# A change to a kernel

A Trainium2 kernel in raw Bass. Each change is traced through the code before it is run; then its result is given, and at the end why.

## The inputs

The reference program's inputs, by name, type and shape:

~~~text
x: float32 [32, 112, 256]
ctx_1024: float32 [32, 375, 256]
mask_1xSxS2_ff0: float32 [1, 112, 375]
g_xattn: float32 [1]
g_ffn: float32 [1]
L0_xattn_kernel_q: float32 [1, 1, 256, 256]
L0_xattn_kernel_k: float32 [1, 1, 256, 256]
L0_xattn_kernel_v: float32 [1, 1, 256, 256]
L0_xattn_bias_q: float32 [256]
L0_xattn_bias_k: float32 [256]
L0_xattn_bias_v: float32 [256]
L0_ffn_q_w: float32 [256, 256]
L0_ffn_q_b: float32 [256]
L0_ffn_k_w: float32 [256, 128]
L0_ffn_k_b: float32 [128]
L0_ffn_v_w: float32 [256, 128]
L0_ffn_v_b: float32 [128]
L0_ffn_o_w: float32 [256, 256]
L0_ffn_o_b: float32 [256]
L0_ffn_router_w: float32 [256, 8]
L0_ffn_router_b: float32 [8]
L0_ffn_w1: float32 [8, 256, 512]
L0_ffn_b1: float32 [8, 512]
L0_ffn_w2: float32 [8, 512, 256]
L0_ffn_b2: float32 [8, 256]
~~~

## The kernel

This version passes the check below. Parts that the changes do not touch are left out, as marked.

~~~python
from contextlib import ExitStack
import concourse.bass as bass
from concourse import mybir
ALU = mybir.AluOpType
ACT = mybir.ActivationFunctionType
AX = mybir.AxisListType
F32 = mybir.dt.float32
BF16 = mybir.dt.bfloat16
U32 = mybir.dt.uint32
I32 = mybir.dt.int32
B, S, D = 32, 112, 256
S2 = 375
KP, KC = 125, 3
DC = D // 128
H, KPH = 16, 8
LAT = H * KPH
STRIPS, SH = 4, 4
E, F = 8, 512
FC = F // 128
T = B * S
TILE = 128
# ... lines 22 to 24 left out
ROW = D + 4
EPS = 1e-5
C_ID = 0
# ... lines 28 to 31 left out
C_P = C_BASE + E
C_TOK = C_P + 1
C_J = C_TOK + B
C_K = C_J + NT
C_N = C_K + T // TILE
# ... lines 37 to 51 left out
def flamingo_block(nc, A, out):
    with ExitStack() as ctx:
# ... lines 54 to 57 left out
        def sem(name):
            return ctx.enter_context(nc.semaphore(name))
        rows_d = nc.dram_tensor("rows_d", (E * CAP, ROW), F32, kind="Internal").ap()
        y_d = nc.dram_tensor("y_d", (2 * T, D), F32, kind="Internal").ap()
        con = sb("con", [128, C_N])
# ... lines 63 to 67 left out
        bk = sb("bk", [128, DC])
# ... lines 69 to 76 left out
        ow = sb("ow", [128, D])
        ob = sb("ob", [128, DC])
        ob_row = sb("ob_row", [S, D])
        rw = sb("rw", [128, DC, E])
        rb = sb("rb", [S, E])
# ... lines 82 to 88 left out
        tri = sb("tri", [S, 128], BF16)
        one = sb("one", [S, 128], BF16)
        eps = sb("eps", [S, 1])
        half = sb("half", [S, 1])
        ident = con[:, C_ID:C_ID + 128]
        desc = con[0:S, C_DESC:C_DESC + E]
        xb = sb("xb", [S, B, D])
        ctx_in = sb("ctx_in", [KP, 2, KC, D])
        ctxT = sb("ctxT", [128, 2, DC, S2])
        kpT = sb("kpT", [128, 2, DC, S2])
        vp_all = sb("vp", [128, 2, KC, D])
        vp = vp_all[0:KP, :, :, :]
        xn = sb("xn", [S, 2, D])
        xnT = sb("xnT", [128, 2, DC, S])
        qpT = sb("qpT", [128, 2, DC, S])
        lgT = sb("lgT", [KP, 2, KC, S])
        att = sb("att", [S, 2, D])
        stats = sb("stats", [S, 2, 6])
        mv = sb("mv", [S, 2, 2])
        vare = sb("vare", [S, 2, 1])
        rstd = sb("rstd", [S, 2, 1])
# ... lines 110 to 113 left out
        hs = sb("hs", [S, 2, D])
        hsT = sb("hsT", [128, 2, DC, S])
        qx = sb("qx", [128, 2, SH, S])
        kT = sb("kT", [128, 2, S])
        vx = sb("vx", [S, 2, H, KPH + 1])
        mx = sb("mx", [S, 2, H])
        pT_all = sb("pT", [128, 2, H, S])
        probs = pT_all[0:S, 0, :, :]
        pT = pT_all[0:S, 1, :, :]
# ... lines 123 to 129 left out
        rden = sb("rden", [S, 2, H])
        ao = sb("ao", [S, 2, H, KPH])
        aoT = sb("aoT", [128, 2, S])
        mlaT = sb("mlaT", [128, 2, DC, S])
        row = sb("row", [S, 2, ROW])
        lg = sb("lg", [S, 2, E])
# ... lines 136 to 145 left out
        oh1 = sb("oh1", [S, 2, E])
        oh2 = sb("oh2", [S, 2, E])
# ... lines 148 to 150 left out
        oh = sb("oh", [S, 2, E], BF16)
        place = sb("place", [S, 2, E])
        pick1 = sb("pick1", [S, 2, E])
        pick2 = sb("pick2", [S, 2, E])
        slotf = sb("slotf", [S, 2, 2])
        slots = sb("slots", [S, 2, 2], U32)
        run = sb("run", [128, 2, E])
# ... lines 158 to 194 left out
        yin = [ctxT[0:S, :, :, :].rearrange("p a b c -> p (a b c)"), kpT[0:S, :, :, :].rearrange("p a b c -> p (a b c)")]
        pa = pb("pa", [128, 2, 512])
        ps = pb("ps", [128, 2, 512])
        pt = pb("pt", [128, 2, 512])
        pm = [pb("pm0", [128, 512]), pb("pm1", [128, 512])]
        s_con = sem("s_con")
        s_w = sem("s_w")
        s_xin = [sem("s_xin0"), sem("s_xin1")]
        s_ctx = [sem("s_ctx0"), sem("s_ctx1")]
        s_setup = sem("s_setup")
        s_bv = sem("s_bv")
        s_tanh = sem("s_tanh")
# ... lines 207 to 214 stand in the diff
        s_kpT = sem("s_kpT")
        s_vpa = sem("s_vpa")
        s_vpb = sem("s_vpb")
        s_vp_a = sem("s_vp_a")
        s_vp_b = sem("s_vp_b")
# ... lines 220 to 222 left out
        s_rstd = sem("s_rstd")
        s_xn = sem("s_xn")
# ... lines 225 to 227 left out
        s_qpT = sem("s_qpT")
        s_sc = sem("s_sc")
        s_lgT = sem("s_lgT")
        s_out = sem("s_out")
        s_att = sem("s_att")
# ... lines 233 to 239 left out
        s_hsT = sem("s_hsT")
        s_hsT_sb = sem("s_hsT_sb")
# ... lines 242 to 244 left out
        s_vx = sem("s_vx")
        s_s0 = sem("s_s0")
        s_s1 = sem("s_s1")
        s_max0 = sem("s_max0")
        s_max1 = sem("s_max1")
        s_sub0 = sem("s_sub0")
        s_sub1 = sem("s_sub1")
        s_T0 = sem("s_T0")
        s_T1 = sem("s_T1")
        s_pT0 = sem("s_pT0")
        s_pT1 = sem("s_pT1")
        s_exp0 = sem("s_exp0")
        s_exp1 = sem("s_exp1")
        s_av = sem("s_av")
        s_rden = sem("s_rden")
        s_ao = sem("s_ao")
        s_aoT = sem("s_aoT")
        s_aoT_sb = sem("s_aoT_sb")
        s_mla = sem("s_mla")
        s_mlaT = sem("s_mlaT")
        s_row = sem("s_row")
        s_tok = sem("s_tok")
        s_rt = sem("s_rt")
        s_lg = sem("s_lg")
# ... lines 269 to 284 left out
        s_oh = sem("s_oh")
        s_prefix = sem("s_prefix")
        s_run = sem("s_run")
        s_place = sem("s_place")
        s_pick = sem("s_pick")
        s_slotf = sem("s_slotf")
        s_slots = sem("s_slots")
        s_scat = [sem("s_scat0"), sem("s_scat1")]
# ... lines 293 to 329 left out
        s_ysum = sem("s_ysum")
        s_out_d = sem("s_out_d")
        s_started = sem("s_started")
        def pos(n):
            return max(n, 0) if isinstance(n, int) else n
# ... lines 335 to 340 stand in the diff
                return lambda lag: 0 <= i - lag < B
            lo, hi = LAST + 2, B - 2
            for i in range(-1, lo):
                iteration(i, i % 2, live(i))
            with eng.Fori(lo, hi - 1, 2) as i:
                iteration(i, 0, lambda lag: True)
                iteration(i + 1, 1, lambda lag: True)
            for i in range(hi, B + LAST):
# ... lines 349 to 360 left out
        def _(sp):
            nc.sync.dma_start(con[:], A["con"]).then_inc(s_con, 16)
            loads = [
                (wk, A["wk"].rearrange("(c p) n -> p c n", p=128)), (wv, A["wv"].rearrange("(c p) n -> p c n", p=128)),
                (wq, A["wq"].rearrange("(c p) n -> p c n", p=128)),
                (bk, A["bk"]), (bq, A["bq"]), (gates, A["gates"]), (maskT, A["maskT"]),
# ... lines 367 to 369 left out
                (fq_b, A["q_b"]), (fk_b, A["k_b"]), (fv_b, A["v_b"]), (ow, A["o_w"][0:LAT, :]), (ob, A["ob"]),
                (ob_row, A["o_b"].partition_broadcast(S)), (rw, A["router_w"].rearrange("(c p) n -> p c n", p=128)),
                (rb, A["router_b"].partition_broadcast(S)),
# ... lines 373 to 392 left out
            for e in range(E):
                r = sp.value_load(zidx[0:1, e:e + 1], min_val=e * CAP, max_val=e * CAP + T)
                nc.sync.dma_start(rows_d[bass.ds(r, TILE), :], zrow[:]).then_inc(s_pad, 16)
            sp.wait_ge(s_table, 2)
            for u in range(2):
                sp.wait_ge(s_scat[u], 16 * B)
            sp.wait_ge(s_pad, 16 * E)
            def load_tile(t, u):
                if not (isinstance(t, int) and t < 4):
                    sp.wait_ge(s_xtT, t - 3)
                    sp.wait_ge(s_dst, t - 3)
                r = sp.value_load(table_r[0:1, t:t + 1] if isinstance(t, int) else table_r[0:1, bass.ds(t, 1)],
                                  min_val=0, max_val=(E - 1) * CAP + T)
                nc.sync.dma_start(xt[:, u, :], rows_d[bass.ds(r, TILE), :]).then_inc(s_xt[u], 16)
# ... lines 407 to 413 left out
            for g in range(B // 2):
                sp.wait_ge(s_ysum, pos(g - 1))
# ... lines 416 to 418 left out
            sp.wait_ge(s_out_d, 16 * (B // 2))
        @block.tensor
        def _(pe):
            mm = nc.tensor.matmul
            pe.wait_ge(s_bv, 8)
            pe.wait_ge(s_setup, SETUP)
            pe.wait_ge(s_con, 16)
            pe.wait_ge(s_w, 16 * N_LOADS)
# ... lines 427 to 441 stand in the diff
                                                   probs[:, 8 * half_ + h, :], ident[0:S, 0:S])
                    return last
                if live(3):
# ... lines 445 to 456 stand in the diff
                        pe.wait_ge(s_mlaT, b(4) + 1)
                        pe.wait_ge(s_row, b(4) + 1)
                    else:
                        pe.wait_ge(s_att, b(2) + 1)
                    for d in range(DC):
                        last = nc.tensor.transpose(pm[1][:, d * S:(d + 1) * S], hs[:, u(2), d * 128:(d + 1) * 128],
                                                   ident[0:S, 0:S])
                    last.then_inc(s_hsT, 1)
                def context_keys(m):
                    for d in range(DC):
                        last = mm(pa[:, m, 0:S2], wk[:, d, m * 128:(m + 1) * 128], ctxT[:, u(0), d, :],
# ... lines 468 to 480 stand in the diff
                        for d in range(DC):
                            mm(pm[0][:, o:o + S], w[:, d, :], hsT[:, u(2), d, :], start=d == 0, stop=d == DC - 1)
                    for d in range(DC):
                        last = mm(pm[0][0:S, 2 * S:2 * S + LAT], hsT[:, u(2), d, :], fv[:, d, :],
                                  start=d == 0, stop=d == DC - 1)
                    last.then_inc(s_qkv, 1)
                if live(3):
                    pe.wait_ge(s_exp1, b(3) + 1)
                    pe.wait_ge(s_pT0, b(3) + 1)
# ... lines 490 to 517 stand in the diff
                        pe.wait_ge(s_vx, b(2) + 1)
                    else:
                        pe.wait_ge(s_qpT, pos(i))
                    for m in range(DC):
                        for d in range(DC):
                            last = mm(pm[0][:, m * S:(m + 1) * S], wq[:, d, m * 128:(m + 1) * 128], xnT[:, u(0), d, :],
                                      start=d == 0, stop=d == DC - 1)
                    last.then_inc(s_qp, 1)
                if live(1):
                    pe.wait_ge(s_kpT, b(1) + 1)
                    pe.wait_ge(s_qpT, b(1) + 1)
# ... lines 529 to 570 stand in the diff
                        mm(o, one[0:32, 0:KP], bv_sum2[:], start=True, stop=False)
                        for d in range(DC):
                            last = mm(o, ctxT[:, u(0), d, c * KP:(c + 1) * KP], wv[:, d, :],
                                      start=False, stop=d == DC - 1)
                    return last
# ... lines 576 to 604 stand in the diff
            pe.wait_ge(s_run, B)
            def expert(t):
                return pe.value_load(table_e[0:1, t:t + 1] if isinstance(t, int) else table_e[0:1, bass.ds(t, 1)],
                                     min_val=0, max_val=E - 1)
            def tiles(t, par, live):
                v, v1 = par % 2, (par + 1) % 2
                if live(t):
                    e = expert(t)
                    pe.wait_ge(s_xtT_sb, t + 1)
                    pe.wait_ge(s_hb, pos(t - 1))
                    for d in range(DC):
                        last = mm(pa[:, v, :], xtT[:, v, d, :], w1[:, bass.ds(e, 1), d, :].rearrange("p o f -> p (o f)"),
                                  start=d == 0, stop=d == DC - 1)
                    last.then_inc(s_h1, 1)
                if live(t + 1):
                    q1 = (par + 1) % 4
                    pe.wait_ge(s_xt[q1], 4 * (t + 1 - q1) + 16)
                    pe.wait_ge(s_xtT_sb, pos(t))
                    for d in range(DC):
                        last = nc.tensor.transpose(pm[v1][:, d * TILE:(d + 1) * TILE],
                                                   xt[:, q1, d * 128:(d + 1) * 128], ident)
                    last.then_inc(s_xtT, 1)
                if live(t - 2):
                    e2 = expert(t - 2)
                    pe.wait_ge(s_hT_sb, pos(t - 1))
                    pe.wait_ge(s_yb, pos(t - 3))
                    for f in range(FC):
                        last = mm(pt[:, v, 0:D], hT[:, v, f, :], w2[:, bass.ds(e2, 1), f, :].rearrange("p o f -> p (o f)"),
                                  start=f == 0, stop=f == FC - 1)
                    last.then_inc(s_h2, 1)
                if live(t - 1):
                    pe.wait_ge(s_hg, pos(t))
                    pe.wait_ge(s_hT_sb, pos(t - 2))
                    for f in range(FC):
                        last = nc.tensor.transpose(ps[:, v1, f * TILE:(f + 1) * TILE], hg[:, v1, f * 128:(f + 1) * 128],
                                                   ident)
                    last.then_inc(s_hT, 1)
            tile_pipeline(pe, tiles)
        @block.scalar
        def _(act):
            a = nc.scalar.activation
            act.wait_ge(s_w, 16 * N_LOADS)
            a(tanh_g[:], gates[:], ACT.Tanh).then_inc(s_tanh, 1)
            act.wait_ge(s_setup, SETUP)
            def iteration(i, par, live):
                u = lambda lag: (par - lag) % 2
# ... lines 651 to 657 stand in the diff
                    nc.scalar.dma_start(b1[:].rearrange("p e f -> p (e f)"), A["b1"].partition_broadcast(128)).then_inc(s_experts, 16)
                    nc.scalar.dma_start(b2[:].rearrange("p e f -> p (e f)"), A["b2"].partition_broadcast(128)).then_inc(s_experts, 16)
                if live(3):
                    act.wait_ge(s_T0, b(3) + 1)
                    act.wait_ge(s_av, pos(b(3)))
# ... lines 663 to 674 stand in the diff
                    act.wait_ge(s_qx, b(2) + 1)
                    a(vx[:, u(2), :, 0:KPH], pm[0][0:S, 2 * S:2 * S + LAT].rearrange("p (h d) -> p h d", h=H),
                      ACT.Copy).then_inc(s_vx, 1)
                if live(3):
                    act.wait_ge(s_T1, b(3) + 1)
                    a(pT[:, 8:16, :].rearrange("p (g j) s -> p g (j s)", g=2), pt[0:S, :, 0:SH * S], ACT.Copy)\
                        .then_inc(s_pT1, 1)
                if live(0):
                    act.wait_ge(s_kpb, i + 1)
                    a(kpT[:, u(0), 1, :], pa[:, 1, 0:S2], ACT.Relu, bias=bk[:, 1:2]).then_inc(s_kpT, 1)
                    act.wait_ge(s_qp, i + 1)
                    for m in range(DC):
                        last = a(qpT[:, u(0), m, :], pm[0][:, m * S:(m + 1) * S], ACT.Relu, bias=bq16[:, m:m + 1],
                                 scale=float(D) ** -0.5)
                    last.then_inc(s_qpT, 1)
# ... lines 690 to 717 stand in the diff
                if live(t):
                    act.wait_ge(s_hb, t + 1)
                    act.wait_ge(s_hT, pos(t - 1))
                    a(hg[:, v, :], hb[:, v, :], ACT.Gelu).then_inc(s_hg, 1)
                if live(t - 1):
                    act.wait_ge(s_hT, pos(t))
                    act.wait_ge(s_h2, pos(t - 2))
                    a(hT[:, v1, :, :].rearrange("p f s -> p (f s)"), ps[:, v1, :], ACT.Copy).then_inc(s_hT_sb, 1)
            tile_pipeline(act, tiles)
            for g in range(B // 2):
                act.wait_ge(s_ysum, g + 1)
                nc.scalar.dma_start(out[2 * g:2 * g + 2].rearrange("b p n -> p b n"), xb[:, 2 * g:2 * g + 2, :])\
                    .then_inc(s_out_d, 16)
        @block.vector
        def _(dve):
            v = nc.vector
            v.memset(vx[:], 1.0).then_inc(s_setup, 1)
            v.memset(one[:], 1.0).then_inc(s_setup, 1)
# ... lines 736 to 740 left out
            v.tensor_copy(tri[:], con[0:S, C_TRI:C_TRI + 128]).then_inc(s_setup, 1)
            v.tensor_copy(run[:, 1, :], con[:, C_BASE:C_BASE + E]).then_inc(s_setup, 1)
            dve.wait_ge(s_w, 16 * N_LOADS)
            v.tensor_copy(fq[:].rearrange("p c (h k) -> p c h k", h=H),
                          fq_raw.rearrange("p c (h k) -> p c h k", k=D // H)[:, :, :, 0:KPH]).then_inc(s_setup, 1)
            v.tensor_scalar(bq16[:], bq[:], float(D) ** -0.5, None, ALU.mult).then_inc(s_setup, 1)
            v.tensor_copy(bv_parts[0], bv).then_inc(s_bv, 1)
            dve.wait_ge(s_bv, 1)
            v.tensor_tensor(bv_rest[0], bv, bv_parts[0], ALU.subtract).then_inc(s_bv, 1)
            v.tensor_scalar(bv_sum[0], bv_parts[0], con[0:32, 0:1], None, ALU.mult).then_inc(s_bv, 1)
# ... lines 751 to 753 left out
            v.tensor_tensor(bv_rest[1], bv_rest[0], bv_parts[1], ALU.subtract).then_inc(s_bv, 1)
            v.scalar_tensor_tensor(out=bv_sum[1], in0=bv_parts[1], scalar=con[0:32, 1:2], in1=bv_sum[0],
                                   op0=ALU.mult, op1=ALU.add).then_inc(s_bv, 1)
# ... lines 757 to 759 left out
            v.scalar_tensor_tensor(out=bv_sum[2], in0=bv_parts[2], scalar=con[0:32, 2:3], in1=bv_sum[1],
                                   op0=ALU.mult, op1=ALU.add).then_inc(s_bv, 1)
            dve.wait_ge(s_tanh, 1)
            v.tensor_scalar(moe_g[:], tanh_g[:, 1:2], 0.3, None, ALU.mult).then_inc(s_moeg, 1)
            dve.wait_ge(s_setup, SETUP - 1)
            dve.wait_ge(s_moeg, 1)
            v.memset(zrow[:, D + 1:D + 2], float(2 * T)).then_inc(s_setup, 1)
            def at(t, b):
                return t[:, b:b + 1, :] if isinstance(b, int) else t[:, bass.ds(b, 1), :]
            def flat(ap):
                return ap.rearrange("p o n -> p (o n)")
# ... lines 771 to 788 stand in the diff
                    dve.wait_ge(s_rz, b(4) + 1)
                    v.tensor_scalar(pr[:, w, :], pe_[:, w, :], rz[:, w, :], None, ALU.mult).then_inc(s_pr, 1)
                    dve.wait_ge(s_pr, b(4) + 1)
                    v.tensor_reduce(m1[:, w, :], pr[:, w, :], AX.X, ALU.max).then_inc(s_m1, 1)
                    dve.wait_ge(s_m1, b(4) + 1)
                    v.scalar_tensor_tensor(out=k1[:, w, :], in0=pr[:, w, :], scalar=m1[:, w, :], in1=desc,
                                               op0=ALU.is_equal, op1=ALU.mult).then_inc(s_k1, 1)
                    dve.wait_ge(s_k1, b(4) + 1)
                    v.tensor_reduce(row[:, w, D:D + 1], k1[:, w, :], AX.X, ALU.max).then_inc(s_x1, 1)
                if live(2):
                    dve.wait_ge(s_qkv, b(2) + 1)
                    dve.wait_ge(s_kT, b(2) + 1)
                    v.scalar_tensor_tensor(
                        out=qx[:, u(2), :, :], in0=pm[0][:, 0:S].unsqueeze(1).broadcast_to([128, SH, S]),
                        scalar=fq_b[:, 0:1], in1=con[:, C_SELQ:C_SELQ + SH].unsqueeze(2).broadcast_to([128, SH, S]),
                        op0=ALU.add, op1=ALU.mult).then_inc(s_qx, 1)
                if live(4):
                    dve.wait_ge(s_x1, b(4) + 1)
                    v.tensor_scalar(oh1[:, w, :], desc, row[:, w, D:D + 1], None, ALU.is_equal).then_inc(s_oh1, 1)
                if live(0):
                    dve.wait_ge(s_xnT, i + 1)
                    v.tensor_copy(xnT[:, u(0), :, :].rearrange("p c s -> p (c s)"), pm[1][:, 0:DC * S]).then_inc(s_xnT_sb, 1)
                if live(4):
                    dve.wait_ge(s_oh1, b(4) + 1)
                    v.scalar_tensor_tensor(out=pr2[:, w, :], in0=oh1[:, w, :], scalar=-2.0, in1=pr[:, w, :],
                                               op0=ALU.mult, op1=ALU.add).then_inc(s_pr2, 1)
                    dve.wait_ge(s_pr2, b(4) + 1)
                    v.tensor_reduce(m2[:, w, :], pr2[:, w, :], AX.X, ALU.max).then_inc(s_m2, 1)
                    dve.wait_ge(s_m2, b(4) + 1)
                    v.scalar_tensor_tensor(out=k2[:, w, :], in0=pr2[:, w, :], scalar=m2[:, w, :], in1=desc,
                                               op0=ALU.is_equal, op1=ALU.mult).then_inc(s_k2, 1)
                    dve.wait_ge(s_k2, b(4) + 1)
                    v.tensor_reduce(xo2[:, w, :], k2[:, w, :], AX.X, ALU.max).then_inc(s_x2e, 1)
                if live(2):
                    dve.wait_ge(s_s0, b(2) + 1)
                    v.tensor_reduce(mx[:, u(2), 0:8], ps[0:S, :, 0:SH * S].rearrange("p g (j t) -> p g j t", j=SH),
                                    AX.X, ALU.max).then_inc(s_max0, 1)
                    dve.wait_ge(s_max0, b(2) + 1)
                    dve.wait_ge(s_T0, pos(b(2)))
                    v.tensor_tensor(probs[:, 0:8, :].rearrange("p (g j) t -> p g j t", g=2),
                                    ps[0:S, :, 0:SH * S].rearrange("p g (j t) -> p g j t", j=SH),
                                    mx[:, u(2), 0:8].rearrange("p (g j) -> p g j", g=2).unsqueeze(3)
                                    .broadcast_to([S, 2, SH, S]), ALU.subtract).then_inc(s_sub0, 1)
                if live(1):
                    dve.wait_ge(s_sc, b(1) + 1)
                    v.scalar_tensor_tensor(out=lgT[:, u(1), :, :].rearrange("p c s -> p (c s)"),
                                               in0=pm[1][0:KP, 0:KC * S], scalar=0.0,
                                               in1=maskT[:].rearrange("p c s -> p (c s)"),
                                               op0=ALU.max, op1=ALU.add).then_inc(s_lgT, 1)
                if live(4):
                    dve.wait_ge(s_x2e, b(4) + 1)
                    v.tensor_scalar(oh2[:, w, :], desc, xo2[:, w, :], None, ALU.is_equal).then_inc(s_oh2, 1)
                    v.tensor_scalar(dsum[:, w, :], m1[:, w, :], m2[:, w, :], 1e-8, ALU.add, ALU.add).then_inc(s_dsum, 1)
                    dve.wait_ge(s_dsum, b(4) + 1)
                    v.reciprocal(rdsum[:, w, :], dsum[:, w, :]).then_inc(s_rdsum, 1)
                    dve.wait_ge(s_oh2, b(4) + 1)
                    v.tensor_tensor(oh[:, w, :], oh1[:, w, :], oh2[:, w, :], ALU.add).then_inc(s_oh, 1)
                    dve.wait_ge(s_rdsum, b(4) + 1)
                    v.tensor_scalar(row[:, w, D + 2:D + 3], m1[:, w, :], rdsum[:, w, :], moe_g[0:S, :], ALU.mult, ALU.mult)
                    v.tensor_scalar(row[:, w, D + 3:D + 4], m2[:, w, :], rdsum[:, w, :], moe_g[0:S, :],
                                        ALU.mult, ALU.mult).then_inc(s_meta, 1)
                if live(-1):
                    n0 = held(dve, 8 * (i + 1 - u(-1)) + 16)
                    dve.wait_ge(s_started, 1)
                    dve.wait_ge(s_xin[u(-1)], n0)
                    v.bn_stats(stats[:, u(-1), :], flat(at(xb, i + 1))).then_inc(s_stats, 1)
                    n0 = held(dve, i + 2)
# ... lines 856 to 892 stand in the diff
                                           in1=flat(at(xb, b(1))), op0=ALU.mult, op1=ALU.add).then_inc(s_x2, 1)
                    n0 = held(dve, b(1) + 1)
                    dve.wait_ge(s_started, 1)
                    dve.wait_ge(s_x2, n0)
                    v.bn_stats(stats2[:, u(1), :], flat(at(xb, b(1)))).then_inc(s_stats2, 1)
                    n0 = held(dve, b(1) + 1)
# ... lines 899 to 924 stand in the diff
            v.tensor_copy(zidx[:], end[0:1, :]).then_inc(s_zidx, 1)
            v.tensor_tensor(cnt[:], end, con[:, C_BASE:C_BASE + E], ALU.subtract).then_inc(s_cnt, 1)
            dve.wait_ge(s_cnt, 1)
            v.tensor_tensor(cnt_k, cnt[:].unsqueeze(2).broadcast_to([128, E, T // TILE]),
                                con[:, C_K:C_N].unsqueeze(1).broadcast_to([128, E, T // TILE]), ALU.is_gt).then_inc(s_cntk, 1)
            dve.wait_ge(s_cntk, 1)
            v.tensor_reduce(ntile[:], cnt_k, AX.X, ALU.add).then_inc(s_ntile, 1)
            dve.wait_ge(s_ntile, 1)
            v.tensor_tensor_scan(ends[:], ones8[:], ntile[:], 0.0, ALU.mult, ALU.add).then_inc(s_ends, 1)
            dve.wait_ge(s_ends, 1)
            J = con[:, C_J:C_J + NT]
            ends_b = ends[:].unsqueeze(1).broadcast_to([128, NT, E])
            v.tensor_tensor(ge, J.unsqueeze(2).broadcast_to([128, NT, E]), ends_b, ALU.is_ge).then_inc(s_ge, 1)
            dve.wait_ge(s_ge, 1)
            v.tensor_reduce(tile_e[:], ge, AX.X, ALU.add).then_inc(s_te, 1)
            v.tensor_tensor(gc, ge, ends_b, ALU.mult).then_inc(s_gc, 1)
            dve.wait_ge(s_gc, 1)
            v.tensor_reduce(tile_s[:], gc, AX.X, ALU.max).then_inc(s_ts, 1)
            dve.wait_ge(s_te, 1)
            v.tensor_scalar(tile_v[:], tile_e[:], float(E) - 0.5, None, ALU.is_lt).then_inc(s_tv, 1)
            dve.wait_ge(s_ts, 1)
            v.tensor_tensor(tile_k[:], J, tile_s[:], ALU.subtract).then_inc(s_tk, 1)
            dve.wait_ge(s_tv, 1)
            v.tensor_tensor(tile_ev[:], tile_e[:], tile_v[:], ALU.mult).then_inc(s_tev, 1)
            dve.wait_ge(s_tk, 1)
            dve.wait_ge(s_tev, 1)
            v.tensor_scalar(tile_er[:], tile_e[:], float(CAP), None, ALU.mult).then_inc(s_ter, 1)
            v.tensor_scalar(tile_d[:], tile_ev[:], -1.0, float(E), ALU.mult, ALU.add).then_inc(s_td, 1)
            v.tensor_copy(table_e[:], tile_ev[0:1, :]).then_inc(s_table, 1)
            dve.wait_ge(s_ter, 1)
            v.scalar_tensor_tensor(out=tile_r[:], in0=tile_k[:], scalar=float(TILE), in1=tile_er[:],
# ... lines 956 to 1075 left out
~~~

## The check

Each version is built for the chip and then run in the instruction-level simulator with its race detector on. The run must end, and the outputs must be finite and agree with the reference within bounds. A version can fail by a data race, a semaphore race, a deadlock, NaN or inf, wrong values, a read of memory that it has not written, or a refusal by the build. The simulator fills memory that was never written with NaN and refuses most reads of bytes that still belong to an earlier tile. The race detector takes semaphore waits and drains, with what follows from them, as order. Queue order serves between TensorE's matmuls and transposes, except in the row-tile case below; on another engine it does not order a compute instruction's write after an earlier compute instruction's read, whatever the distance. It also counts as data races, when nothing orders them, two engines on one PSUM bank and 32-partition quadrant, reads included; two matmuls from different row tiles of one tiling mode into one bank and quadrant; and two Pool instructions in which different Q7 cores both read or both write the same 16 partitions, the cores being counted from each operand's start partition. A wait on an engine's compute instruction covers its earlier compute instructions. Most reads of SBUF or PSUM bytes last written under another tensor's name are refused, padding included.

## Change 1, to the kernel above

~~~diff
--- before.py
+++ after.py
@@ -207,8 +207,7 @@
         s_moeg = sem("s_moeg")
         s_experts = sem("s_experts")
         s_ctxT = sem("s_ctxT")
-        s_ctxT_v = sem("s_ctxT_v")
-        s_ctxT_a = sem("s_ctxT_a")
+        s_ctxT_sb = sem("s_ctxT_sb")
         s_kpa = sem("s_kpa")
         s_kpb = sem("s_kpb")
         s_kpT0 = sem("s_kpT0")
@@ -335,6 +334,7 @@
         def held(eng, n):
             return n if isinstance(n, int) else eng.to_reg(n)
         LAST = 4
+        P_EXP = SH * S
         SETUP = 10
         def pipeline(eng, iteration):
             def live(i):
@@ -427,15 +427,6 @@
             def iteration(i, par, live):
                 u = lambda lag: (par - lag) % 2
                 b = lambda lag: i - lag
-                if live(0):
-                    pe.wait_ge(s_vp_b, pos(i))
-                    pe.wait_ge(s_vp_a, pos(i))
-                    pe.wait_ge(s_ctx[u(0)], 8 * (i - u(0) + 2))
-                    for d in range(DC):
-                        for c in range(KC):
-                            last = nc.tensor.transpose(pa[:, d, c * KP:(c + 1) * KP],
-                                                       ctx_in[:, u(0), c, d * 128:(d + 1) * 128], ident[0:KP, 0:KP])
-                    last.then_inc(s_ctxT, 1)
                 def keys_on_partitions(half_):
                     for h in range(8):
                         last = nc.tensor.transpose(pt[0:S, h // SH, (h % SH) * S:(h % SH + 1) * S],
@@ -445,12 +436,26 @@
                     pe.wait_ge(s_exp0, b(3) + 1)
                     pe.wait_ge(s_pT1, pos(b(3)))
                     keys_on_partitions(0).then_inc(s_T0, 1)
-                if live(4):
-                    pe.wait_ge(s_mlaT, b(4) + 1)
+                if live(0):
+                    pe.wait_ge(s_vp_b, pos(i))
+                    pe.wait_ge(s_vp_a, pos(i))
+                    pe.wait_ge(s_ctx[u(0)], 8 * (i - u(0) + 2))
+                    for d in range(DC):
+                        for c in range(KC):
+                            last = nc.tensor.transpose(pa[:, d, c * KP:(c + 1) * KP],
+                                                       ctx_in[:, u(0), c, d * 128:(d + 1) * 128], ident[0:KP, 0:KP])
+                    last.then_inc(s_ctxT, 1)
+                if live(4):
                     pe.wait_ge(s_aoT_sb, b(4) + 1)
-                    for d in range(DC):
-                        last = mm(pm[0][0:S, 0:E], mlaT[:, u(4), d, :], rw[:, d, :], start=d == 0, stop=d == DC - 1)
-                    last.then_inc(s_rt, 1)
+                    if live(2):
+                        pe.wait_ge(s_att, b(2) + 1)
+                    else:
+                        pe.wait_ge(s_lg, b(4))
+                    mm(pm[1][0:S, 0:D], aoT[:, u(4), :], ow[:, :], start=True, stop=True)
+                    for m in range(DC):
+                        last = mm(pm[1][:, D + m * S:D + (m + 1) * S], ow[:, m * 128:(m + 1) * 128], aoT[:, u(4), :],
+                                  start=True, stop=True)
+                    last.then_inc(s_mla, 1)
                 if live(2):
                     pe.wait_ge(s_hs, b(2) + 1)
                     if live(4):
@@ -468,13 +473,21 @@
                                   start=d == 0, stop=d == DC - 1)
                     return last
                 if live(0):
-                    pe.wait_ge(s_ctxT_v, i + 1)
-                    pe.wait_ge(s_ctxT_a, i + 1)
+                    pe.wait_ge(s_ctxT_sb, i + 1)
                     context_keys(0).then_inc(s_kpa, 1)
+                if live(4):
+                    pe.wait_ge(s_mlaT, b(4) + 1)
+                    if live(2):
+                        pe.wait_ge(s_hsT_sb, b(2) + 1)
+                    else:
+                        pe.wait_ge(s_row, b(4) + 1)
+                    for d in range(DC):
+                        last = mm(pm[1][0:S, 0:E], mlaT[:, u(4), d, :], rw[:, d, :], start=d == 0, stop=d == DC - 1)
+                    last.then_inc(s_rt, 1)
                 if live(2):
                     pe.wait_ge(s_hsT_sb, b(2) + 1)
                     if live(4):
-                        pe.wait_ge(s_lg, b(4) + 1)
+                        pe.wait_ge(s_aoT_sb, b(4) + 1)
                     else:
                         pe.wait_ge(s_qpT, pos(i))
                     for w, o in ((fq, 0), (fk, S)):
@@ -490,28 +503,32 @@
                     keys_on_partitions(1).then_inc(s_T1, 1)
                 if live(0):
                     pe.wait_ge(s_xn, i + 1)
-                    if live(2):
+                    if live(4):
+                        pe.wait_ge(s_lg, b(4) + 1)
+                    elif live(2):
                         pe.wait_ge(s_hsT_sb, b(2) + 1)
                     else:
                         pe.wait_ge(s_xnT_sb, pos(i))
+                        pe.wait_ge(s_att, pos(b(1)))
                     for d in range(DC):
                         last = nc.tensor.transpose(pm[1][:, d * S:(d + 1) * S], xn[:, u(0), d * 128:(d + 1) * 128],
                                                    ident[0:S, 0:S])
                     last.then_inc(s_xnT, 1)
-                if live(0):
                     context_keys(1).then_inc(s_kpb, 1)
-                def scores(half_):
-                    for k in range(2):
-                        st = slice(32 * (2 * half_ + k), 32 * (2 * half_ + k) + 32)
-                        for j in range(SH):
-                            last = mm(ps[0:S, k, j * S:(j + 1) * S], qx[st, u(2), j, :], kT[st, u(2), :],
-                                      start=True, stop=True)
-                    return last
+                def score(half_, n):
+                    k, j = n // SH, n % SH
+                    st = slice(32 * (2 * half_ + k), 32 * (2 * half_ + k) + 32)
+                    return mm(ps[0:S, k, j * S:(j + 1) * S], qx[st, u(2), j, :], kT[st, u(2), :],
+                              start=True, stop=True)
                 if live(2):
                     pe.wait_ge(s_qx, b(2) + 1)
                     pe.wait_ge(s_kT, b(2) + 1)
                     pe.wait_ge(s_sub1, pos(b(2)))
-                    scores(0).then_inc(s_s0, 1)
+                    if live(5):
+                        pe.wait_ge(s_run, b(5) + 1)
+                    for n in range(8):
+                        last = score(0, n)
+                    last.then_inc(s_s0, 1)
                 if live(0):
                     pe.wait_ge(s_xnT_sb, i + 1)
                     if live(2):
@@ -529,42 +546,12 @@
                     if live(0):
                         pe.wait_ge(s_xnT_sb, i + 1)
                     else:
-                        pe.wait_ge(s_hsT_sb, b(2) + 1)
+                        pe.wait_ge(s_lg, b(4) + 1)
                     for c in range(KC):
                         for d in range(DC):
                             last = mm(pm[1][0:KP, c * S:(c + 1) * S], kpT[:, u(1), d, c * KP:(c + 1) * KP],
                                       qpT[:, u(1), d, :], start=d == 0, stop=d == DC - 1)
                     last.then_inc(s_sc, 1)
-                if live(3):
-                    pe.wait_ge(s_pT1, b(3) + 1)
-                    if live(0):
-                        pe.wait_ge(s_qpT, i + 1)
-                    elif live(2):
-                        pe.wait_ge(s_vx, b(2) + 1)
-                    else:
-                        pe.wait_ge(s_lg, b(4) + 1)
-                    for h in range(H):
-                        last = mm(pm[0][0:S, h * (KPH + 1):(h + 1) * (KPH + 1)], pT[:, h, :], vx[:, u(3), h, :],
-                                  start=True, stop=True)
-                    last.then_inc(s_av, 1)
-                if live(2):
-                    pe.wait_ge(s_sub0, b(2) + 1)
-                    scores(1).then_inc(s_s1, 1)
-                if live(4):
-                    pe.wait_ge(s_oh, b(4) + 1)
-                    if live(3):
-                        pe.wait_ge(s_ao, b(3) + 1)
-                    else:
-                        pe.wait_ge(s_lg, b(4) + 1)
-                    mm(pm[0][:, 0:E], tri[:, :], oh[:, u(4), :], start=True, stop=True)
-                    mm(pm[0][:, E:2 * E], one[:, :], oh[:, u(4), :], start=True, stop=True).then_inc(s_prefix, 1)
-                if live(1):
-                    pe.wait_ge(s_lgT, b(1) + 1)
-                    pe.wait_ge(s_vp_a, b(1) + 1)
-                    pe.wait_ge(s_vp_b, b(1) + 1)
-                    for c in range(KC):
-                        last = mm(pm[1][0:S, 0:D], lgT[:, u(1), c, :], vp[:, u(1), c, :], start=c == 0, stop=c == KC - 1)
-                    last.then_inc(s_out, 1)
                 def values(cs):
                     for c in cs:
                         o = pa[0:KP, c // 2, (c % 2) * D:(c % 2 + 1) * D]
@@ -576,29 +563,57 @@
                 if live(0):
                     pe.wait_ge(s_kpT0, i + 1)
                     values((0, 1)).then_inc(s_vpa, 1)
+                def weighted(h):
+                    return mm(pm[0][0:S, h * (KPH + 1):(h + 1) * (KPH + 1)], pT[:, h, :], vx[:, u(3), h, :],
+                              start=True, stop=True)
                 if live(3):
-                    pe.wait_ge(s_ao, b(3) + 1)
-                    if live(4):
-                        pe.wait_ge(s_run, b(4) + 1)
-                    nc.tensor.transpose(pm[0][:, 0:S], ao[:, u(3), :, :].rearrange("p h d -> p (h d)"),
-                                        ident[0:S, 0:S]).then_inc(s_aoT, 1)
+                    pe.wait_ge(s_pT1, b(3) + 1)
+                    if live(0):
+                        pe.wait_ge(s_qpT, i + 1)
+                    elif live(2):
+                        pe.wait_ge(s_vx, b(2) + 1)
+                    else:
+                        pe.wait_ge(s_aoT_sb, b(4) + 1)
+                    for h in range(2):
+                        weighted(h)
+                if live(1):
+                    pe.wait_ge(s_lgT, b(1) + 1)
+                    pe.wait_ge(s_vp_a, b(1) + 1)
+                    pe.wait_ge(s_vp_b, b(1) + 1)
+                for c in range(KC):
+                    if live(1):
+                        last = mm(pm[1][0:S, 0:D], lgT[:, u(1), c, :], vp[:, u(1), c, :], start=c == 0, stop=c == KC - 1)
+                        if c == KC - 1:
+                            last.then_inc(s_out, 1)
+                    if live(3):
+                        for h in range(2 + 2 * c, 4 + 2 * c):
+                            weighted(h)
+                if live(2):
+                    pe.wait_ge(s_sub0, b(2) + 1)
+                for n in range(7):
+                    if live(2):
+                        score(1, n)
+                    if live(3):
+                        weighted(8 + n)
+                if live(4):
+                    pe.wait_ge(s_oh, b(4) + 1)
+                    if not live(2):
+                        pe.wait_ge(s_sub1, B)
+                        pe.wait_ge(s_run, b(4))
+                    mm(ps[:, 1, P_EXP:P_EXP + E], tri[:, :], oh[:, u(4), :], start=True, stop=True)
+                    mm(ps[:, 1, P_EXP + E:P_EXP + 2 * E], one[:, :], oh[:, u(4), :], start=True, stop=True)\
+                        .then_inc(s_prefix, 1)
+                if live(2):
+                    score(1, 7).then_inc(s_s1, 1)
+                if live(3):
+                    weighted(15).then_inc(s_av, 1)
                 if live(0):
                     pe.wait_ge(s_kpT, i + 1)
                     values((2,)).then_inc(s_vpb, 1)
                 if live(3):
-                    pe.wait_ge(s_aoT_sb, b(3) + 1)
-                    if live(1):
-                        pe.wait_ge(s_att, b(1) + 1)
-                    elif live(2):
-                        pe.wait_ge(s_hsT_sb, b(2) + 1)
-                    else:
-                        pe.wait_ge(s_mlaT, b(4) + 1)
-                        pe.wait_ge(s_row, b(4) + 1)
-                    mm(pm[1][0:S, 0:D], aoT[:, u(3), :], ow[:, :], start=True, stop=True)
-                    for m in range(DC):
-                        last = mm(pm[1][:, D + m * S:D + (m + 1) * S], ow[:, m * 128:(m + 1) * 128], aoT[:, u(3), :],
-                                  start=True, stop=True)
-                    last.then_inc(s_mla, 1)
+                    pe.wait_ge(s_ao, b(3) + 1)
+                    nc.tensor.transpose(pm[0][:, 0:S], ao[:, u(3), :, :].rearrange("p h d -> p (h d)"),
+                                        ident[0:S, 0:S]).then_inc(s_aoT, 1)
             pipeline(pe, iteration)
             pe.wait_ge(s_table, 2)
             pe.wait_ge(s_experts, 16 * 4)
@@ -651,7 +666,9 @@
                 b = lambda lag: i - lag
                 if live(0):
                     act.wait_ge(s_ctxT, i + 1)
-                    a(ctxT[:, u(0), 1, :], pa[:, 1, 0:S2], ACT.Copy).then_inc(s_ctxT_a, 1)
+                    for d in range(DC):
+                        last = a(ctxT[:, u(0), d, :], pa[:, d, 0:S2], ACT.Copy)
+                    last.then_inc(s_ctxT_sb, 1)
                 if isinstance(i, int) and i == 1:
                     nc.scalar.dma_start(w1[:], A["w1"].rearrange("e (c p) f -> p e c f", p=128)).then_inc(s_experts, 16)
                     nc.scalar.dma_start(w2[:], A["w2"].rearrange("e (c p) f -> p e c f", p=128)).then_inc(s_experts, 16)
@@ -663,12 +680,21 @@
                     a(pT[:, 0:8, :].rearrange("p (g j) s -> p g (j s)", g=2), pt[0:S, :, 0:SH * S], ACT.Copy)\
                         .then_inc(s_pT0, 1)
                 if live(4):
+                    act.wait_ge(s_mla, b(4) + 1)
+                    for m in range(DC):
+                        last = a(mlaT[:, u(4), m, :], pm[1][:, D + m * S:D + (m + 1) * S], ACT.Identity,
+                                 bias=ob[:, m:m + 1])
+                    last.then_inc(s_mlaT, 1)
+                if live(3):
+                    act.wait_ge(s_sub1, b(3) + 1)
+                    a(probs[:, 8:16, :], probs[:, 8:16, :], ACT.Exp, scale=float(KPH) ** -0.5).then_inc(s_exp1, 1)
+                if live(0):
+                    act.wait_ge(s_kpa, i + 1)
+                    a(kpT[:, u(0), 0, :], pa[:, 0, 0:S2], ACT.Relu, bias=bk[:, 0:1]).then_inc(s_kpT0, 1)
+                if live(4):
                     act.wait_ge(s_nmx, b(4) + 1)
                     a(pe_[:, u(4), :], lg[:, u(4), :], ACT.Exp, bias=nmx[:, u(4), :], scale=1.0,
                       accum_out=zs[:, u(4), :]).then_inc(s_pe, 1)
-                if live(0):
-                    act.wait_ge(s_kpa, i + 1)
-                    a(kpT[:, u(0), 0, :], pa[:, 0, 0:S2], ACT.Relu, bias=bk[:, 0:1]).then_inc(s_kpT0, 1)
                 if live(2):
                     act.wait_ge(s_qkv, b(2) + 1)
                     a(kT[:, u(2), :], pm[0][:, S:2 * S], ACT.Identity, bias=fk_b[:, 0:1]).then_inc(s_kT, 1)
@@ -690,28 +716,19 @@
                 if live(2):
                     act.wait_ge(s_sub0, b(2) + 1)
                     a(probs[:, 0:8, :], probs[:, 0:8, :], ACT.Exp, scale=float(KPH) ** -0.5).then_inc(s_exp0, 1)
+                if live(0):
+                    act.wait_ge(s_vpa, i + 1)
+                    a(vp[:, u(0), 0:2, :].rearrange("p c n -> p (c n)"), pa[0:KP, 0, :], ACT.Relu).then_inc(s_vp_a, 1)
                 if live(1):
                     act.wait_ge(s_out, b(1) + 1)
                     act.wait_ge(s_x2, pos(b(1) - 1))
                     a(att[:, u(1), :], pm[1][0:S, 0:D], ACT.Relu).then_inc(s_att, 1)
                 if live(0):
-                    act.wait_ge(s_vpa, i + 1)
-                    a(vp[:, u(0), 0:2, :].rearrange("p c n -> p (c n)"), pa[0:KP, 0, :], ACT.Relu).then_inc(s_vp_a, 1)
+                    act.wait_ge(s_vpb, i + 1)
+                    a(vp[:, u(0), 2, :], pa[0:KP, 1, 0:D], ACT.Relu).then_inc(s_vp_b, 1)
                 if live(3):
                     act.wait_ge(s_aoT, b(3) + 1)
                     a(aoT[:, u(3), :], pm[0][:, 0:S], ACT.Identity, bias=fv_b[:, 0:1]).then_inc(s_aoT_sb, 1)
-                if live(2):
-                    act.wait_ge(s_sub1, b(2) + 1)
-                    a(probs[:, 8:16, :], probs[:, 8:16, :], ACT.Exp, scale=float(KPH) ** -0.5).then_inc(s_exp1, 1)
-                if live(0):
-                    act.wait_ge(s_vpb, i + 1)
-                    a(vp[:, u(0), 2, :], pa[0:KP, 1, 0:D], ACT.Relu).then_inc(s_vp_b, 1)
-                if live(3):
-                    act.wait_ge(s_mla, b(3) + 1)
-                    for m in range(DC):
-                        last = a(mlaT[:, u(3), m, :], pm[1][:, D + m * S:D + (m + 1) * S], ACT.Identity,
-                                 bias=ob[:, m:m + 1])
-                    last.then_inc(s_mlaT, 1)
             pipeline(act, iteration)
             def tiles(t, par, live):
                 v, v1 = par % 2, (par + 1) % 2
@@ -771,18 +788,28 @@
             def iteration(i, par, live):
                 u = lambda lag: (par - lag) % 2
                 b = lambda lag: i - lag
-                if live(0):
-                    dve.wait_ge(s_ctxT, i + 1)
-                    v.tensor_copy(ctxT[:, u(0), 0, :], pa[:, 0, 0:S2]).then_inc(s_ctxT_v, 1)
+                if live(2):
+                    dve.wait_ge(s_hsT, b(2) + 1)
+                    v.tensor_copy(hsT[:, u(2), :, :].rearrange("p c s -> p (c s)"), pm[1][:, 0:DC * S]).then_inc(s_hsT_sb, 1)
+                if live(4):
+                    if not (isinstance(i, int) and b(4) < 2):
+                        dve.wait_ge(s_scat[u(4)], 16 * (b(4) - u(4)))
+                    dve.wait_ge(s_mla, b(4) + 1)
+                    dve.wait_ge(s_mlaT, b(4) + 1)
+                    v.tensor_tensor(row[:, u(4), 0:D], pm[1][0:S, 0:D], ob_row[:], ALU.add).then_inc(s_row, 1)
+                    v.tensor_copy(row[:, u(4), D + 1:D + 2],
+                                  con[0:S, C_TOK + b(4):C_TOK + b(4) + 1] if isinstance(i, int)
+                                  else con[0:S, bass.ds(b(4) + C_TOK, 1)]).then_inc(s_tok, 1)
                 if live(4):
                     w = u(4)
                     dve.wait_ge(s_rt, b(4) + 1)
-                    v.tensor_tensor(lg[:, w, :], pm[0][0:S, 0:E], rb[:], ALU.add).then_inc(s_lg, 1)
+                    v.tensor_tensor(lg[:, w, :], pm[1][0:S, 0:E], rb[:], ALU.add).then_inc(s_lg, 1)
                     dve.wait_ge(s_lg, b(4) + 1)
                     v.tensor_reduce(nmx[:, w, :], lg[:, w, :], AX.X, ALU.max, negate=True).then_inc(s_nmx, 1)
-                if live(2):
-                    dve.wait_ge(s_hsT, b(2) + 1)
-                    v.tensor_copy(hsT[:, u(2), :, :].rearrange("p c s -> p (c s)"), pm[1][:, 0:DC * S]).then_inc(s_hsT_sb, 1)
+                if live(0):
+                    dve.wait_ge(s_rstd, i + 1)
+                    v.tensor_scalar(xn[:, u(0), :], flat(at(xb, i)), mv[:, u(0), 0:1], rstd[:, u(0), :],
+                                    ALU.subtract, ALU.mult).then_inc(s_xn, 1)
                 if live(4):
                     dve.wait_ge(s_pe, b(4) + 1)
                     v.reciprocal(rz[:, w, :], zs[:, w, :]).then_inc(s_rz, 1)
@@ -856,37 +883,6 @@
                     dve.wait_ge(s_started, 1)
                     dve.wait_ge(s_stats, n0)
                     v.bn_aggr(mv[:, u(-1), :], stats[:, u(-1), :]).then_inc(s_mv, 1)
-                if live(3):
-                    av = pm[0][0:S, 0:H * (KPH + 1)].rearrange("p (h d) -> p h d", h=H)
-                    dve.wait_ge(s_av, b(3) + 1)
-                    v.reciprocal(rden[:, u(3), :].unsqueeze(2), av[:, :, KPH:KPH + 1]).then_inc(s_rden, 1)
-                    dve.wait_ge(s_rden, b(3) + 1)
-                    v.tensor_tensor(ao[:, u(3), :, :], av[:, :, 0:KPH],
-                                    rden[:, u(3), :].unsqueeze(2).broadcast_to([S, H, KPH]), ALU.mult).then_inc(s_ao, 1)
-                if live(2):
-                    dve.wait_ge(s_s1, b(2) + 1)
-                    v.tensor_reduce(mx[:, u(2), 8:16], ps[0:S, :, 0:SH * S].rearrange("p g (j t) -> p g j t", j=SH),
-                                    AX.X, ALU.max).then_inc(s_max1, 1)
-                if live(4):
-                    w, old = u(4), u(5)
-                    dve.wait_ge(s_prefix, b(4) + 1)
-                    dve.wait_ge(s_run, pos(b(4)))
-                    v.tensor_tensor(place[:, w, :], pm[0][0:S, 0:E], run[0:S, old, :], ALU.add).then_inc(s_place, 1)
-                    v.tensor_tensor(run[:, w, :], pm[0][:, E:2 * E], run[:, old, :], ALU.add).then_inc(s_run, 1)
-                    dve.wait_ge(s_place, b(4) + 1)
-                    v.scalar_tensor_tensor(out=pick1[:, w, :], in0=oh1[:, w, :], scalar=1.0, in1=place[:, w, :],
-                                           op0=ALU.mult, op1=ALU.mult, accum_out=slotf[:, w, 0:1])
-                    v.scalar_tensor_tensor(out=pick2[:, w, :], in0=oh2[:, w, :], scalar=1.0, in1=place[:, w, :],
-                                               op0=ALU.mult, op1=ALU.mult, accum_out=slotf[:, w, 1:2]).then_inc(s_slotf, 1)
-                    dve.wait_ge(s_slotf, b(4) + 1)
-                    v.tensor_copy(slots[:, w, :], slotf[:, w, :]).then_inc(s_slots, 1)
-                if live(2):
-                    dve.wait_ge(s_max1, b(2) + 1)
-                    dve.wait_ge(s_T1, pos(b(2)))
-                    v.tensor_tensor(probs[:, 8:16, :].rearrange("p (g j) t -> p g j t", g=2),
-                                    ps[0:S, :, 0:SH * S].rearrange("p g (j t) -> p g j t", j=SH),
-                                    mx[:, u(2), 8:16].rearrange("p (g j) -> p g j", g=2).unsqueeze(3)
-                                    .broadcast_to([S, 2, SH, S]), ALU.subtract).then_inc(s_sub1, 1)
                 if live(1):
                     dve.wait_ge(s_att, b(1) + 1)
                     v.scalar_tensor_tensor(out=flat(at(xb, b(1))), in0=att[:, u(1), :], scalar=tanh_g[0:S, 0:1],
@@ -899,26 +895,46 @@
                     dve.wait_ge(s_started, 1)
                     dve.wait_ge(s_stats2, n0)
                     v.bn_aggr(mv2[:, u(1), :], stats2[:, u(1), :]).then_inc(s_mv2, 1)
-                if live(-1):
-                    dve.wait_ge(s_rstd, i + 2)
-                    v.tensor_scalar(xn[:, u(-1), :], flat(at(xb, i + 1)), mv[:, u(-1), 0:1], rstd[:, u(-1), :],
-                                    ALU.subtract, ALU.mult).then_inc(s_xn, 1)
+                if live(3):
+                    av = pm[0][0:S, 0:H * (KPH + 1)].rearrange("p (h d) -> p h d", h=H)
+                    dve.wait_ge(s_av, b(3) + 1)
+                    v.reciprocal(rden[:, u(3), :].unsqueeze(2), av[:, :, KPH:KPH + 1]).then_inc(s_rden, 1)
+                    dve.wait_ge(s_rden, b(3) + 1)
+                    v.tensor_tensor(ao[:, u(3), :, :], av[:, :, 0:KPH],
+                                    rden[:, u(3), :].unsqueeze(2).broadcast_to([S, H, KPH]), ALU.mult).then_inc(s_ao, 1)
+                if live(2):
+                    dve.wait_ge(s_s1, b(2) + 1)
+                    v.tensor_reduce(mx[:, u(2), 8:16], ps[0:S, :, 0:SH * S].rearrange("p g (j t) -> p g j t", j=SH),
+                                    AX.X, ALU.max).then_inc(s_max1, 1)
+                if live(4):
+                    w, old = u(4), u(5)
+                    dve.wait_ge(s_prefix, b(4) + 1)
+                    dve.wait_ge(s_run, pos(b(4)))
+                    v.tensor_tensor(place[:, w, :], ps[0:S, 1, P_EXP:P_EXP + E], run[0:S, old, :], ALU.add).then_inc(s_place, 1)
+                    v.tensor_tensor(run[:, w, :], ps[:, 1, P_EXP + E:P_EXP + 2 * E], run[:, old, :], ALU.add).then_inc(s_run, 1)
                 if live(1):
                     dve.wait_ge(s_rstd2, b(1) + 1)
                     v.tensor_scalar(hs[:, u(1), :], flat(at(xb, b(1))), mv2[:, u(1), 0:1], rstd2[:, u(1), :],
                                     ALU.subtract, ALU.mult).then_inc(s_hs, 1)
+                if live(2):
+                    dve.wait_ge(s_max1, b(2) + 1)
+                    dve.wait_ge(s_T1, pos(b(2)))
+                    v.tensor_tensor(probs[:, 8:16, :].rearrange("p (g j) t -> p g j t", g=2),
+                                    ps[0:S, :, 0:SH * S].rearrange("p g (j t) -> p g j t", j=SH),
+                                    mx[:, u(2), 8:16].rearrange("p (g j) -> p g j", g=2).unsqueeze(3)
+                                    .broadcast_to([S, 2, SH, S]), ALU.subtract).then_inc(s_sub1, 1)
+                if live(4):
+                    dve.wait_ge(s_place, b(4) + 1)
+                    v.scalar_tensor_tensor(out=pick1[:, w, :], in0=oh1[:, w, :], scalar=1.0, in1=place[:, w, :],
+                                           op0=ALU.mult, op1=ALU.mult, accum_out=slotf[:, w, 0:1])
+                    v.scalar_tensor_tensor(out=pick2[:, w, :], in0=oh2[:, w, :], scalar=1.0, in1=place[:, w, :],
+                                               op0=ALU.mult, op1=ALU.mult, accum_out=slotf[:, w, 1:2]).then_inc(s_slotf, 1)
+                    dve.wait_ge(s_slotf, b(4) + 1)
+                    v.tensor_copy(slots[:, w, :], slotf[:, w, :]).then_inc(s_slots, 1)
+                if live(1):
                     dve.wait_ge(s_hs, b(1) + 1)
                     v.scalar_tensor_tensor(out=flat(at(xb, b(1))), in0=hs[:, u(1), :], scalar=tanh_g[0:S, 1:2],
                                            in1=flat(at(xb, b(1))), op0=ALU.mult, op1=ALU.add).then_inc(s_base, 1)
-                if live(3):
-                    if not (isinstance(i, int) and b(3) < 2):
-                        dve.wait_ge(s_scat[u(3)], 16 * (b(3) - u(3)))
-                    dve.wait_ge(s_mla, b(3) + 1)
-                    dve.wait_ge(s_mlaT, b(3) + 1)
-                    v.tensor_tensor(row[:, u(3), 0:D], pm[1][0:S, 0:D], ob_row[:], ALU.add).then_inc(s_row, 1)
-                    v.tensor_copy(row[:, u(3), D + 1:D + 2],
-                                  con[0:S, C_TOK + b(3):C_TOK + b(3) + 1] if isinstance(i, int)
-                                  else con[0:S, bass.ds(b(3) + C_TOK, 1)]).then_inc(s_tok, 1)
             pipeline(dve, iteration)
             end = run[:, (B - 1) % 2, :]
             dve.wait_ge(s_run, B)
~~~

### Trace

1. Diff in order.
 - Semaphores: `s_ctxT_v` and `s_ctxT_a` merge into `s_ctxT_sb`.
 - `P_EXP = SH * S` = 448 is added.
 - PE start: the ctx transposes into `pa` move after `keys_on_partitions(0)`. The o_w matmuls into `pm[1]` move from lag 3 at the end to lag 4 before the hs transposes.
 - PE router: the matmul goes to `pm[1][0:S, 0:E]`, after `context_keys(0)`. The qkv guard becomes `s_aoT_sb`.
 - PE xn transpose: the guard becomes `s_lg` when lag 4 is live, and `s_att` is added beside `s_xnT_sb`. `scores` becomes `score(half_, n)`, with an `s_run` guard at lag 5.
 - PE scores of lag 1: the drain guard becomes `s_lg`.
 - PE tail: `weighted` is interleaved with out and score(1). Prefix matmuls go to `ps[:, 1, 448:464]`. The ao transpose goes last.
 - ACT: both ctxT copies are now here, mlaT moves to lag 4, exp1 moves to lag 3, and the vp copies are reordered.
 - DVE: the hsT copy comes first, then row/tok at lag 4, then lg from `pm[1]`. xn moves to lag 0, and place/run read `ps`.

2. Merged ctxT semaphore. ACT waits `s_ctxT, i + 1`, copies `pa[:, 0]` and `pa[:, 1]`, and the last copy increments `s_ctxT_sb`. PE waits `s_ctxT_sb, i + 1` before `context_keys(0)` overwrites `pa` bank 0. A wait on the second copy covers the first, and DVE no longer touches these banks here. Both halves of ctxT are written before being read.

3. Prefix operands in `ps` bank 1. Columns 448 to 463 lie inside the 512 fp32 of one bank, and scores use 0 to 447. Could DVE read bank 1 for `place` while `score(1, 7)` still writes it? While lag 2 is live, the `s_s1, b(2) + 1` wait for max1 stands before `place`, and `s_s1` is raised by `score(1, 7)`. In the drain there are no scores. The next write is `score(0, 0)` one iteration later, with `s_run, b(5) + 1`: at i = 5 that is 1, raised at i = 4. At i = 34 the guards are `s_sub1, 32` and `s_run, 30`, both reached by i = 33.

4. Row tiles in bank 1. `score(1, 4..7)` use rows 96:128, and `score(0, 4..7)` use rows 32:64. They are separated by the `s_sub0` wait and the `s_sub1` wait. The prefix matmuls contract over 112 partitions, so they are not another 32-row tile of that mode. Their start=True clears has_written bits, not data, as the Trainium skill's PSUM page states, and no accumulation group is open in `ps`. Nothing is lost.

5. Interleave of out and weighted. The out group accumulates in `pm[1]` over three c, while weighted writes `pm[0]`, so the clearing of bits in one bank does not reach the other group. With lag 1 alone live (i = 1), only out is issued.

6. exp1 at lag 3. Sub1 for block 0 runs at i = 2, and ACT at i = 3 waits `s_sub1, 1` and raises `s_exp1` to 1. PE at i = 3 waits `s_exp1, 1` before T1. Sub1 for block 1 waits `s_T1, 1` before overwriting `probs[8:16]`. The order holds.

7. xn at lag 0. Statistics for block i are made at i - 1, and the xn transpose waits `s_xn, i + 1`. On DVE the first trip, i = -1, makes stats and mv only. At i = 0, xn reads `mv[:, 0]` and rstd after `s_rstd, 1`, and PE's xn transpose follows. Its other guards are `s_xnT_sb, 0` and `s_att, 0`. The rstd instruction lies in left-out lines.

8. `pm[1]` at the front of an iteration. PE at i = 4 waits `s_aoT_sb, 1` (block 0, transposed at the end of i = 3) and `s_att, 3` (block 2, whose out was issued at i = 3), then issues the o_w matmuls and raises `s_mla` to 1. Next in PE order is the lag 2 block: `pe.wait_ge(s_hs, b(2) + 1)` is 3, for hs made by DVE at i = 3. Then, since lag 4 is live, come the unchanged lines `pe.wait_ge(s_mlaT, b(4) + 1)` and `pe.wait_ge(s_row, b(4) + 1)`, so `s_row >= 1`. Only after these do the transposes raise `s_hsT` to 3.

9. Who raises `s_row` to 1? Formerly DVE did it at lag 3, at the end of iteration 3, one iteration before PE needed it. That block is removed. The new one sits at lag 4, so block 0 gets its row in iteration 4. Does DVE reach it? DVE's iteration 4 begins with
 `dve.wait_ge(s_hsT, b(2) + 1)`, that is `s_hsT >= 3`,
 and then the hsT copy. Only then come the scatter guard (skipped, since b(4) = 0), `s_mla`, `s_mlaT`, and the `tensor_tensor` that raises `s_row`.

10. Values at that point. `s_hsT` was raised at i = 2 and i = 3, so it holds 2. Its third increment is on the transpose behind PE's `s_row >= 1`. `s_row` holds 0, because lag 4 was not live at i = -1 to 3. PE waits for DVE's row, and DVE waits for PE's transpose. Both streams run in order past these waits, so neither can skip ahead.

11. Could ACT break the cycle? ACT at i = 4 copies ctxT, then pT0, then waits `s_mla, 1` and raises `s_mlaT` to 1. This satisfies PE's first wait and nothing more. It raises neither `s_row` nor `s_hsT`. The row addition on DVE is the printed increment of `s_row`, and the hs transpose that of `s_hsT`.

12. Is something met before i = 4? At i = 2 and 3, lag 4 is dead, so the hs transposes wait on `s_att, b(2) + 1` instead: 1 and 2, raised at i = 1 and 2. DVE's first wait is then met. qkv waits `s_qpT, i`, and scores into `pm[1]` wait `s_xnT_sb, i + 1`. The out matmul waits `s_lgT`, after DVE has read the scores, and ACT's att copy precedes the next use of `pm[1]`. weighted at i = 3 waits `s_qpT, 4`, after ACT's last read of qp, and the ao transpose waits `s_ao, 1`. No unordered access shows in these trips.

13. Weighing. The `ps` move, the interleave and the merged semaphore close on printed waits. The pair PE `s_row >= 1` before `s_hsT`, and DVE `s_hsT >= 3` before `s_row`, forms a cycle at i = 4 on every schedule. The forecast is that the run stops there with PE and DVE waiting on each other.

Verdict before the run: it deadlocks (chance of passing: 2 in 100).

### Result

The version deadlocked.

~~~text
DeadlockException: Deadlock detected!
simulate(): machine quiescent with 33 timeline(s) still parked — deadlock:
  core 0 I-2871: parked on SemWait { wait: SyncWait { sync_type: semaphore, id: 113, ant_name: Some("s_kpa"), wait_mode: sem_ge_imm, wait_value: Some(5), wait_reg: None }, receive_overhead_ns: 8 }
  core 0 I-3438: parked on SemWait { wait: SyncWait { sync_type: semaphore, id: 141, ant_name: Some("s_hsT"), wait_mode: sem_ge_imm, wait_value: Some(3), wait_reg: None }, receive_overhead_ns: 7 }
  core 0 I-5045: parked on SemWait { wait: SyncWait { sync_type: semaphore, id: 122, ant_name: Some("s_mv"), wait_mode: sem_ge_imm, wait_value: Some(6), wait_reg: None }, receive_overhead_ns: 35 }
[cut]
~~~

## Trying a fix

Steps 8 to 10 found it: `s_hsT` at 3 is DVE's first wait in iteration 4. `s_kpa` at 5 is ACT's, behind PE's stuck queue; `s_mv` at 6 likely awaits later DVE statistics. The message is cut. Row must precede the hsT copy.

~~~diff
--- before.py
+++ after.py
@@ -789,7 +789,4 @@
                 u = lambda lag: (par - lag) % 2
                 b = lambda lag: i - lag
-                if live(2):
-                    dve.wait_ge(s_hsT, b(2) + 1)
-                    v.tensor_copy(hsT[:, u(2), :, :].rearrange("p c s -> p (c s)"), pm[1][:, 0:DC * S]).then_inc(s_hsT_sb, 1)
                 if live(4):
                     if not (isinstance(i, int) and b(4) < 2):
@@ -801,4 +798,7 @@
                                   con[0:S, C_TOK + b(4):C_TOK + b(4) + 1] if isinstance(i, int)
                                   else con[0:S, bass.ds(b(4) + C_TOK, 1)]).then_inc(s_tok, 1)
+                if live(2):
+                    dve.wait_ge(s_hsT, b(2) + 1)
+                    v.tensor_copy(hsT[:, u(2), :, :].rearrange("p c s -> p (c s)"), pm[1][:, 0:DC * S]).then_inc(s_hsT_sb, 1)
                 if live(4):
                     w = u(4)
~~~

At i = 4 DVE now needs only `s_mla` and `s_mlaT`, which PE and ACT raise before any hs transpose. `s_row` then releases PE, and its transposes release the hsT copy, the router and `lg`. The reads of `pm[1]` stay ordered. The scatter guard now precedes the copy, but asks for block b(4) - 2, whose slots are ready two trips earlier. Left-out Pool lines and a race hidden behind iteration 4 remain the risk. Chance of passing: 85 in 100.

The patched version passed the check.

The pass confirms that no second fault stood behind the cycle for this check; the patched version was not run on a chip. The patch cures the fault by order alone. The row addition had to come first anyway, since the transposes overwrite `pm[1]`; only the `tok` copy ahead of the hsT copy is order the cure does not need. The forecast's remark on Pool rested on left-out lines. PE's own wait on `s_row` is not among the lines shown of the cut message; it follows from the code, and the pass of the patch bears it out.

## Why change 1 failed

The rule comes from the code: a stream stops at an unmet wait, so two streams must not each hold, behind such a wait, the increment the other awaits. Before the change the row of block 0 was made at the end of i = 3, so the same PE waits needed nothing from iteration 4 of DVE or ACT. A chip would hang too, since the hang page of the Trainium skill names unsatisfiable semaphore waits as a cause.

The trace in hindsight. The forecast of the trace was right: steps 8 to 10 decided it, and their counts hold. The result bears out step 11 as well, since ACT got past `s_mla`.

Three side remarks are false. Step 3 says "In the drain there are no scores". The drain loop runs i = 30 to 35 and lag 2 is live through i = 33, so only i = 34 and 35 have none. Step 3 also names `score(0, 0)` as the next write to bank 1. With `k = n // SH`, `score(0, 0)` writes bank 0 and `score(0, 4)` is the first into bank 1; the `s_run` wait stands before both. Step 5 says "With lag 1 alone live (i = 1)", but lag 0 is live there too. None of these touches the finding.

Step 7 rested in part on the left-out rstd lines; the patched version's pass gives no sign against it.

To carry over. When a block whose increment another engine awaits moves, to another lag or only within its iteration, or when a wait moves ahead of it, recount that wait in each kind of iteration, starting with the first where the lag is live. Check that the increment does not stand, directly or through a third engine, behind a wait on something the waiting engine issues only afterwards.
